# A change to a kernel

A Trainium2 kernel in raw Bass. Each change is traced through the code before it is run; then its result is given, and at the end why.

## The inputs

From the reference program:

~~~python
kernel_name = 'mk_adaln_d1_jaxref_r4_e501ff'
_drawn_inputs = setup_inputs
def setup_inputs(seed: int=0):
    np.random.seed(seed)
    _w = jnp.asarray
    def _L0_attn_setup():
        import jax, jax.numpy as jnp
        import numpy as np
        N_HEAD = 16
        key = jax.random.key(seed)
        k1, k2, k3 = jax.random.split(key, 3)
        B, T, C = (4, 512, 512)
        x = jax.random.normal(k1, (B, T, C), dtype=jnp.float32)
        W_attn = jax.random.normal(k2, (3 * C, C), dtype=jnp.float32) * 0.02
        W_proj = jax.random.normal(k3, (C, C), dtype=jnp.float32) * 0.02
        return {'x': x, 'W_attn': W_attn, 'W_proj': W_proj}
    _L0_attn_in = _L0_attn_setup()
    def _L0_ffn_setup():
        import jax, jax.numpy as jnp
        import numpy as np
        B, P = (32, 64)
        DIMS = [512, 1024, 1024, 512]
        key = jax.random.key(seed)
        ks = jax.random.split(key, 7)
        def lin(k, fan_out, fan_in):
            s = 1.0 / np.sqrt(fan_in)
            return jax.random.uniform(k, (fan_out, fan_in), jnp.float32, -s, s)
        return {'classifier_input': jax.random.normal(ks[0], (B, P, DIMS[0]), jnp.float32), 'W1': lin(ks[1], DIMS[1], DIMS[0]), 'b1': jax.random.uniform(ks[2], (DIMS[1],), jnp.float32, -0.02, 0.02), 'W2': lin(ks[3], DIMS[2], DIMS[1]), 'b2': jax.random.uniform(ks[4], (DIMS[2],), jnp.float32, -0.02, 0.02), 'W3': lin(ks[5], DIMS[3], DIMS[2]), 'b3': jax.random.uniform(ks[6], (DIMS[3],), jnp.float32, -0.02, 0.02)}
    _L0_ffn_in = _L0_ffn_setup()
    _L0_c = _w((lambda *s: np.random.randn(*s).astype(np.float32) * 0.05)(8, 512))
    _L0_wmod = _w((lambda *s: np.random.randn(*s).astype(np.float32) * 0.05)(512, 6 * 512) * 512 ** (-0.5))
    _d = {'L0_attn_x': _L0_attn_in['x'], 'L0_attn_W_attn': _L0_attn_in['W_attn'], 'L0_attn_W_proj': _L0_attn_in['W_proj'], 'L0_ffn_W1': _L0_ffn_in['W1'], 'L0_ffn_b1': _L0_ffn_in['b1'], 'L0_ffn_W2': _L0_ffn_in['W2'], 'L0_ffn_b2': _L0_ffn_in['b2'], 'L0_ffn_W3': _L0_ffn_in['W3'], 'L0_ffn_b3': _L0_ffn_in['b3'], 'L0_c': _L0_c, 'L0_wmod': _L0_wmod}
    _x0 = _d['L0_attn_x']
    _d['L0_attn_x'] = jax.random.normal(jax.random.fold_in(jax.random.key(seed), 1), (8, 512, 512), dtype=_x0.dtype)
    del _x0
    return _d
def setup_inputs(seed=0):
    import zlib
    import numpy as np
    out = dict(_drawn_inputs(seed))
    spreads = {}
    factors = {'L0_attn_W_attn': 8.0,
     'L0_attn_W_proj': 8.0,
     'L0_ffn_W1': 10.56,
     'L0_ffn_b1': 64.0,
     'L0_ffn_b2': 64.0,
     'L0_ffn_b3': 63.723,
     'L0_ffn_W2': 2.973}
    for name, (base, spread) in spreads.items():
        noise = np.random.default_rng([zlib.crc32(name.encode()), seed]).standard_normal(out[name].shape)
        drawn = base * np.exp(spread * noise) if base else spread * noise
        out[name] = jnp.asarray(drawn.astype(out[name].dtype))
    for name, factor in factors.items():
        out[name] = (out[name] * factor).astype(out[name].dtype)
    return out
~~~

## The kernel

This version passes the check below. Parts that the changes do not touch are left out, as marked.

~~~python
from contextlib import ExitStack
import concourse.bass as bass
from concourse import mybir
F32 = mybir.dt.float32
F32R = mybir.dt.float32r
F16 = mybir.dt.float16
BF16 = mybir.dt.bfloat16
ALU = mybir.AluOpType
ACT = mybir.ActivationFunctionType
AX = mybir.AxisListType
P = 128
B, T, C = 8, 512, 512
H, D = 16, 32
F = 1024
NC_ = C // P
NF = F // P
NT = T // P
PAIRS = H // 2
GROUPS = H // 4
UNITS = 5
# ... lines 21 to 24 left out
GATE_FLOOR = 0.25
VW = 3 * D + 1
TERMS = ((0, 0), (0, 1), (1, 0))
def f32(ap):
    return ap.bitcast(F32)
def wait_apart(engine, sem, value, held):
    engine.wait_ge(*held)
    engine.wait_ge(sem, value)
class Memory:
# ... lines 34 to 39 left out
    def sem(self, name):
        return self.ctx.enter_context(self.nc.semaphore(name))
def build(nc, x, wqkv_t, wproj_t, w1_t, b1_c, w2_t, b2_c, w3_t, b3, c_t, wmod, attn_dram, gate_dram, y_dram,
          y2_dram, x2_dram, out):
    with ExitStack() as ctx:
        mem = Memory(nc, ctx)
        ident = mem.sb("ident", [P, P])
# ... lines 47 to 53 left out
SHIFT, SCALE, GATE = range(3)
MOD_LOADS = [(3 * s + j, j) for s in range(2) for j in (SHIFT, SCALE)] + [(3 * s + GATE, s) for s in range(2)]
W_BLOCK = 2 * P
W_ORDER = [0, C, 2 * C, W_BLOCK, C + W_BLOCK, 2 * C + W_BLOCK]
BY_QUERY = ((0, 0, 3, 0), (1, 0, 2, 0), (1, 0, 0, 384), (2, 1, 3, 0), (3, 1, 2, 0), (3, 1, 0, 384),
            (4, 0, 1, 0), (4, 1, 1, 256))
BY_KEY = ((0, 0, 0, 0), (1, 0, 3, 0), (1, 0, 1, 128), (2, 1, 0, 0), (3, 1, 3, 0), (3, 1, 1, 128),
# ... lines 61 to 63 left out
def diagonals(bank, u, by_key):
    first = {t: col if by_key else col + P * t for u2, _, t, col in (BY_KEY if by_key else BY_QUERY) if u2 == u}
    if u in (0, 2):
        at = list(first.values())[0]
        return bank[:, at:at + P]
    if u == 4:
        at = 0 if by_key else P
        return bank[:].rearrange("p (h n) -> p h n", h=2)[:, :, at:at + P]
    at = min(first.values())
# ... lines 73 to 75 left out
TURN, QK, V = "turn", "qk", "v"
def qk(f):
    return [(QK, f, c) for c in range(NC_)]
# ... lines 79 to 81 left out
SEQUENCE = [(TURN, c) for c in range(NC_)] + qk(0) + qk(1) + qk(2) + qk(3) + values(0, 0) + values(0, 1) \
# ... lines 83 to 89 left out
SLOT_ORDER = [(NEXT_FROM + i) % PAIRS for i in range(PAIRS)]
WORK = {p: [[] for _ in range(UNITS)] for p in SLOT_ORDER}
# ... lines 92 to 96 left out
def last_item(item):
    return item[0] == TURN or item[-1] == (NC_ - 1 if item[0] == QK else 1)
def unit_of(item):
    return item if item[0] == TURN else item[:-1]
ORDER = [unit_of(i) for i in SEQUENCE if last_item(i)]
LIN = len(ORDER)
assert LIN % 2 == 0
def attention(nc, mem, x, wqkv_t, c_t, wmod, ident, mod_cols, attn_dram, gate_dram):
# ... lines 105 to 109 left out
    silu = mem.sb("silu", [P, NC_, B])
# ... lines 111 to 116 left out
    mod_now = mem.sb("mod_now", [P, 2 * NC_])
    full = mem.sb("full", [P, 2, T])
    h = mem.sb("h_parts", [P, 2, NC_, T], F32R)
    qk_parts = mem.sb("qk_parts", [P, 2, 2, 2, T], F32R)
    stack = [mem.sb(f"stack{g}", [P, 2, 4, T], F32R) for g in range(GROUPS // 2)]
    with ExitStack() as raw_ctx:
        raw = Memory(nc, raw_ctx).sb("wqkv_raw", [P, NC_, 3 * C])
    stack += [mem.sb(f"stack{g}", [P, 2, 4, T], F32R) for g in range(GROUPS // 2, GROUPS)]
# ... lines 125 to 127 left out
    with ExitStack() as gate_ctx:
        gmem = Memory(nc, gate_ctx)
        sign = gmem.sb("gate_sign", [B, 2, C])
        gates = gmem.sb("gates", [B, 2, C])
    prob = mem.sb("prob", [P, UNITS, 512])
    with ExitStack() as wm_ctx:
        wm = Memory(nc, wm_ctx).sb("wmod_sb", [P, 2, NC_, C])
# ... lines 135 to 138 left out
    o = mem.sb("o_rows", [P, 2, NT, P])
    score_bank, key_bank, lin_bank = mem.banks("score", 2), mem.banks("key_score", 2), mem.banks("lin", 2)
    o_bank, turn_bank = mem.banks("o_bank", 1)[0], mem.banks("turn", 1)[0]
# ... lines 142 to 155 stand in the diff
    key_done, prob_ready, lo_dve, lo_pool, pv_done, o_taken, o_scaled, consts, ones_ready = (
        mem.sem(n) for n in ("key_done", "prob_ready", "lo_dve", "lo_pool", "pv_done", "o_taken", "o_scaled",
                             "consts", "ones_ready"))
    o_out = [mem.sem(f"o_out{g}") for g in range(2)]
# ... lines 160 to 166 stand in the diff
    def w_block(tile, k):
        return tile[:, :, W_ORDER[k]:W_ORDER[k] + W_BLOCK]
    def w_ready(f):
        at = (f % 2) * C + f // 2 * P
        return 1 + max(k for k, first in enumerate(W_ORDER) if first <= at < first + W_BLOCK)
    def load_mod(engine, i):
        column, half = MOD_LOADS[i]
        engine.dma_start(wm[:, half], wmod.rearrange("(c p) n -> p c n", p=P)[:, :, column * C:(column + 1) * C])\
# ... lines 175 to 180 stand in the diff
        place = ORDER.index((V, g, t))
        return max([NT * o[1] + o[2] + 1 for i, o in enumerate(ORDER[:place]) if o[0] == V and (place - i) % 2 == 0],
                   default=0)
    def unit_no(b, p, u):
        return PAIRS * UNITS * b + UNITS * p + u
    def behind(b, p, lag, first):
        if p < lag:
            return None if first else (b - 1, p - lag + PAIRS)
        return (b, p - lag) if p - lag < PAIRS else None
    def work(b, p, u, more):
# ... lines 191 to 195 left out
        return late + [(b + 1 if p >= NEXT_FROM else b, item) for item in WORK[p][u]]
    def before_first():
        return [item for p in range(NEXT_FROM, PAIRS) for step in WORK[p] for item in step]
# ... lines 199 to 207 left out
    with nc.Block() as block:
        @block.sync
        def _(sp):
            def load_x(n):
                for t in range(NT):
# ... lines 213 to 224 stand in the diff
            for g in range(2):
                sp.sem_inc(o_out[g], 16)
            load_x(0)
# ... lines 228 to 246 stand in the diff
                        after_item(n, item)
                    done = behind(b, p, 4, first)
                    if u == 1 and done and done[1] % 2:
# ... lines 250 to 255 left out
            for g in range(2):
                sp.wait_ge(o_out[g], 16 + 16 * B * GROUPS // 2)
            sp.wait_ge(gates_out, 16)
        @block.gpsimd
        def _(pool):
            nc.gpsimd.memset(minus_half[:], -0.5).then_inc(consts, 1)
            nc.gpsimd.memset(ident[:], 0.0).then_inc(pool_step, 1)
            nc.gpsimd.memset(ident_bf[:], 0.0).then_inc(pool_step, 1)
            nc.gpsimd.memset(mask_qk[:], 0.0).then_inc(pool_step, 1)
            nc.gpsimd.memset(mask_kq[:], 0.0).then_inc(pool_step, 1)
            pool.wait_ge(consts, 1)
            pool.wait_ge(pool_step, 4)
            for m in (ident, ident_bf):
                nc.gpsimd.affine_select(out=m[:], in_=m[:], compare_op=ALU.not_equal, fill=1.0, base=0,
                                        pattern=[[-1, P]], channel_multiplier=1).then_inc(pool_step, 1)
            nc.gpsimd.affine_select(out=mask_qk[:], in_=mask_qk[:], compare_op=ALU.is_ge, fill=MASKED, base=0,
                                    pattern=[[-1, P]], channel_multiplier=1).then_inc(pool_step, 1)
            nc.gpsimd.affine_select(out=mask_kq[:], in_=mask_kq[:], compare_op=ALU.is_ge, fill=MASKED, base=0,
                                    pattern=[[1, P]], channel_multiplier=-1).then_inc(pool_step, 1)
            pool.sem_inc(lo_pool, len(LO_ON_POOL))
            pool.sem_inc(o_scaled, SCALED_CREDITS)
            def ones(g):
                pool.wait_ge(ones_ready, g + 1)
                nc.gpsimd.memset(f32(stack[g][3 * D:3 * D + 2, 1, :, :]), 1.0).then_inc(ones_ready, 1)
# ... lines 280 to 282 left out
            nc.gpsimd.memset(v[:, :, :, 3 * D:VW], 1.0).then_inc(ones_ready, 1)
            ones(0)
            pool.wait_ge(ones_ready, 2)
            inverse_deviation(0)
            def low_part(n, item):
# ... lines 288 to 294 stand in the diff
                g, t = item[1:3]
                hs = slice(g * H // 2, (g + 1) * H // 2)
                rest = full[:, ORDER.index((V, g, t)) % 2, 0:C // 2].rearrange("p (h d) -> p h d", d=D)
                pool.wait_ge(v_mid_ready, v_no(n, g, t) + 1)
                nc.gpsimd.tensor_tensor(v[:, t, hs, 0:D], rest, v[:, t, hs, 2 * D:3 * D], ALU.subtract)\
                    .then_inc(v_split, 1)
            for item in before_first():
                low_part(0, item)
# ... lines 303 to 313 stand in the diff
                        pool.wait_ge(prob_ready, KEY_CREDITS + unit_no(*key, u) + 1)
                        nc.gpsimd.tensor_tensor(prob_lo[:, key[1] % 2, u, :], prob[:, u, :],
                                                prob_hi[:, key[1] % 2, u, :], ALU.subtract).then_inc(lo_pool, 1)
                    done = behind(b, p, 4, first)
                    if u == 0 and done:
# ... lines 319 to 321 left out
                        if q % 2 == 0:
                            pool.wait_ge(o_out[g % 2], 16 + 16 * (GROUPS // 2 * n + g // 2))
                        nc.gpsimd.tensor_tensor(
                            o[:, g % 2, :, q % 2 * 2 * D:(q % 2 + 1) * 2 * D].rearrange("p t (h d) -> p t h d", h=2),
                            o_sum[:, q % 2], o_rcp[:, q % 2].to_broadcast([P, NT, 2, D]), ALU.mult)\
# ... lines 327 to 332 left out
        @block.scalar
        def _(act):
            act.dma_start(cc[:], c_t.rearrange("(c p) b -> p c b", p=P)).then_inc(c_in, 16)
            for i in range(2):
                load_mod(act, i)
            act.sem_inc(prob_ready, KEY_CREDITS)
            act.sem_inc(turn_taken, 1)
            act.sem_inc(max_in[PAIRS - 1], 32)
            def modulate(n, c):
                if c == 0:
# ... lines 343 to 351 stand in the diff
                nc.scalar.copy(qk_parts[:, f // 2 % 2, f % 2, 0, :], lin_bank_of((QK, f))[:]).then_inc(lin_act, 1)
            def v_high_parts(n, g, t):
                def heads(ap):
                    return ap.rearrange("p (h d) -> p h d", d=D)
                hs = slice(g * H // 2, (g + 1) * H // 2)
                nc.scalar.copy(v[:, t, hs, D:2 * D], heads(lin_bank_of((V, g, t))[:, 0:C // 2])).then_inc(lin_act, 1)
                act.wait_ge(lin_taken, LIN_CREDITS + lin_no(n, (V, g, t)) + 1)
                nc.scalar.copy(v[:, t, hs, 2 * D:3 * D], heads(full[:, ORDER.index((V, g, t)) % 2, 0:C // 2]))\
                    .then_inc(v_mid_ready, 1)
            def after_item(n, item, very_first=False):
                if not last_item(item):
                    return
                unit = unit_of(item)
# ... lines 365 to 370 stand in the diff
                elif item[0] == QK:
                    qk_hi(item[1])
                else:
                    v_high_parts(n, item[1], item[2])
            def weights_high(k):
                act.wait_ge(raw_in[k], 16)
# ... lines 377 to 393 stand in the diff
                        bank = key_bank[(UNITS * q + u) % 2]
                        act.wait_ge(key_done, unit_no(n, q, u) + 1)
                        if u == 0:
                            act.wait_ge(pv_done, PV_CREDITS + H * n + 2 * (q - 2) + 2)
                        nc.scalar.activation(prob_hi[:, q % 2, u, :], bank[:], ACT.Exp, scale=SOFTMAX_SCALE,
                                             bias=P_SHIFT)
                        if u in LO_ON_DVE:
                            act.wait_ge(lo_dve, len(LO_ON_DVE) * (PAIRS * n + q) + LO_ON_DVE.index(u) + 1)
                        else:
                            act.wait_ge(lo_pool, len(LO_ON_POOL) * (PAIRS * n + q) + LO_ON_POOL.index(u) + 1)
                        nc.scalar.activation(prob[:, u, :], bank[:], ACT.Exp, scale=SOFTMAX_SCALE, bias=P_SHIFT)\
                            .then_inc(prob_ready, 1)
                    turned = behind(b, p, 1, first)
                    if u == 2 and turned:
                        n, q = turned
                        act.wait_ge(turn_taken, 1 + PAIRS * n + q + 1)
                        for part in range(2):
                            act.dma_start(f32(stack[q // 2][3 * D + part:3 * D + part + 1, 0, 2 * (q % 2):2 * (q % 2) + 2, :]),
# ... lines 412 to 416 left out
        def _(dve):
            dve.sem_inc(lin_taken, LIN_CREDITS)
            dve.sem_inc(v_split, V_CREDITS)
            dve.sem_inc(score_taken, SCORE_CREDITS)
            dve.sem_inc(lo_dve, len(LO_ON_DVE))
            dve.sem_inc(o_taken, O_CREDITS)
# ... lines 423 to 432 left out
            def take_mod(n):
                nc.vector.tensor_copy(mod_now[:], mod_cols[:, 0, :, n]).then_inc(mod_ready, 1)
            def normalise(n, tiles):
                dve.wait_ge(rstd_ready, n + 1)
                for t in tiles:
# ... lines 438 to 444 stand in the diff
                                        f32(qk_parts[:, f // 2 % 2, f % 2, 0, :]), ALU.subtract).then_inc(lin_taken, 1)
            def heads(ap):
                return ap.rearrange("p (h d) -> p h d", d=D)
            def v_rest(n, g, t):
                hs = slice(g * H // 2, (g + 1) * H // 2)
                before = v_before(g, t)
                if before:
                    dve.wait_ge(v_split, V_CREDITS + V_UNITS * n + before)
                rest = heads(full[:, ORDER.index((V, g, t)) % 2, 0:C // 2])
                nc.vector.tensor_tensor(rest, heads(lin_bank_of((V, g, t))[:, 0:C // 2]), v[:, t, hs, D:2 * D],
                                        ALU.subtract).then_inc(lin_taken, 1)
            def after_item(n, item):
                if not last_item(item):
                    return
                if item[0] == TURN:
                    dve.wait_ge(lin_act, lin_no(n, item) + 1)
                    h_high(n, item[1])
                    return
                dve.wait_ge(lin_act, lin_no(n, unit_of(item)) + 1)
                if item[0] == QK:
                    qk_lo(item[1])
                else:
                    v_rest(n, item[1], item[2])
            def weights_low(k):
                dve.wait_ge(w_hi, k + 1)
# ... lines 470 to 493 stand in the diff
            nc.vector.reciprocal(silu[:], silu[:]).then_inc(silu_step, 1)
            dve.wait_ge(silu_step, 2)
            nc.vector.tensor_tensor(silu[:], silu[:], cc[:], ALU.mult).then_inc(silu_step, 1)
# ... lines 497 to 513 stand in the diff
                    dve.wait_ge(o_scaled, PAIRS * n + q + 1)
                parts = o_bank[:, 0:NT * VW].rearrange("p (t w) -> p t w", t=NT)
                nc.vector.tensor_reduce(o_sum[:, q % 2, :, hh, :],
                                        parts[:, :, 0:3 * D].rearrange("p t (k d) -> p t d k", k=3),
                                        axis=AX.X, op=ALU.add)
# ... lines 519 to 526 stand in the diff
                        dve.wait_ge(turn_done, PAIRS * n + q + 1)
                        dve.wait_ge(max_in[(q - 1) % PAIRS], 32 * (n + 1 if q else n))
                        nc.vector.tensor_scalar_mul(max_rows[:, 0, :], turn_bank[0:2 * NT, 0:P], -1.0)\
                            .then_inc(max_hi, 1)
                        dve.wait_ge(max_hi, PAIRS * n + q + 1)
                        nc.vector.scalar_tensor_tensor(
                            out=max_rows[:, 1, :], in0=turn_bank[0:2 * NT, 0:P], scalar=-1.0,
                            in1=f32(max_rows[:, 0, :]), op0=ALU.mult, op1=ALU.subtract).then_inc(turn_taken, 1)
                    weighted = behind(b, p, 3, first)
                    if weighted and u in (2, 4):
                        gather_output(*weighted, u // 2 - 1)
                    if p < PAIRS:
                        bank = score_bank[(UNITS * p + u) % 2]
                        dve.wait_ge(score_done, unit_no(b, p, u) + 1)
                        if u == 4:
                            last = nc.vector.reduce_max(row_max[:, p % 2, :, 1],
                                                        bank[:].rearrange("p (h k) -> p h k", h=2), AX.X)
# ... lines 544 to 548 left out
                    key = behind(b, p, 2, first)
                    if key and u in LO_ON_DVE:
                        dve.wait_ge(prob_ready, KEY_CREDITS + unit_no(*key, u) + 1)
                        nc.vector.tensor_tensor(prob_lo[:, key[1] % 2, u, :], prob[:, u, :],
                                                prob_hi[:, key[1] % 2, u, :], ALU.subtract).then_inc(lo_dve, 1)
                    for n, item in work(b, p, u, more):
                        after_item(n, item)
                    if more and (p, u) in STATS_AT:
                        row_stats(b + 1, (STATS_AT.index((p, u)),))
# ... lines 558 to 560 left out
                    if more and (p, u) in NORM_AT:
                        normalise(b + 1, (NORM_AT.index((p, u)),))
            over_batches(dve, slot)
        @block.tensor
        def _(pe):
# ... lines 566 to 572 stand in the diff
            def qk_terms(n, f, c):
                if f == 0:
                    pe.wait_ge(h_low, NC_ * n + c + 1)
                if isinstance(n, int) and n == 0 and c == 0:
                    pe.wait_ge(w_lo, w_ready(f))
                at = (f % 2) * C + (f // 2) * P
                for k, (wl, hl) in enumerate(TERMS):
                    mm = nc.tensor.matmul(lin_bank_of((QK, f))[:], wqkv[:, wl, c, at:at + P], h[:, hl, c, :],
                                          start=(c == 0 and k == 0), stop=(c == NC_ - 1 and k == 2))
                return mm
            def v_terms(n, g, t, i):
                at = 2 * C + g * C // 2
                if isinstance(n, int) and n == 0 and i == 0:
                    pe.wait_ge(w_lo, 1 + W_ORDER.index(at))
                for c in (2 * i, 2 * i + 1):
                    for k, (wl, hl) in enumerate(TERMS):
                        mm = nc.tensor.matmul(lin_bank_of((V, g, t))[:, 0:C // 2], h[:, hl, c, t * P:(t + 1) * P],
                                              wqkv[:, wl, c, at:at + C // 2],
# ... lines 591 to 598 stand in the diff
                elif item[0] == QK:
                    mm = qk_terms(n, item[1], item[2])
                else:
# ... lines 602 to 631 stand in the diff
                    pe.wait_ge(score_taken, unit_no(b, p, u) + 1)
                    nc.tensor.matmul(diagonals(bank, u, False), ident_bf[:], mask_for(mask_qk, u),
                                     start=True, stop=False, skip_group_check=True)
                if key:
                    bank = key_bank[(UNITS * key[1] + u) % 2]
                    pe.wait_ge(prob_ready, unit_no(*key, u) + 1)
                    nc.tensor.matmul(diagonals(bank, u, True), ident_bf[:], mask_for(mask_kq, u),
                                     start=True, stop=False, skip_group_check=True)
            def scores_by_query(b, p, u):
# ... lines 641 to 646 stand in the diff
                    mm = nc.tensor.matmul(bank[:, col:col + n], rows[:, 0, t * P:(t + 1) * P], rows[:, 1, 0:n],
                                          start=False, stop=True,
                                          skip_group_check=True)
                mm.then_inc(score_done, 1)
            def scores_by_key(b, p, u):
                bank = key_bank[(UNITS * p + u) % 2]
                if u == 0:
                    pe.wait_ge(max_in[p], (64 if p == PAIRS - 1 else 32) + 32 * b)
                for _, hh, t, col in (r for r in BY_KEY if r[0] == u):
                    head, n = 2 * p + hh, T - P * t
                    rows = stack[head // 4][0:3 * D + 2, :, head % 4, :]
                    mm = nc.tensor.matmul(bank[:, col:col + n], rows[:, 1, t * P:(t + 1) * P], rows[:, 0, t * P:T],
                                          start=False, stop=True,
                                          skip_group_check=True)
                mm.then_inc(key_done, 1)
            def weighted_values(b, p, hh):
                head = 2 * p + hh
                if hh == 0:
                    pe.wait_ge(lo_dve, len(LO_ON_DVE) * (PAIRS * b + p + 2))
                    pe.wait_ge(lo_pool, len(LO_ON_POOL) * (PAIRS * b + p + 2))
                    if p % (PAIRS // 2) == 0:
                        pe.wait_ge(v_split, V_CREDITS + V_UNITS * b + NT * (p // (PAIRS // 2) + 1))
                pe.wait_ge(o_taken, O_CREDITS + H * b + head)
                place = {t: (u, col) for u, h2, t, col in BY_KEY if h2 == hh}
                for i in range(NT):
                    for j in range(i + 1):
                        u, col = place[j]
                        at = col + P * (i - j)
                        for part, low in ((prob_hi, 0), (prob_lo, D)):
                            mm = nc.tensor.matmul(o_bank[:, i * VW + low:(i + 1) * VW], part[:, p % 2, u, at:at + P],
                                                  v[:, j, head, low:VW], start=(j == 0 and part is prob_hi),
                                                  stop=(j == i and part is prob_lo))
# ... lines 679 to 691 stand in the diff
                        scores_by_query(b, p, u)
                    if key:
                        scores_by_key(*key, u)
                    turned = behind(b, p, 1, first)
                    if u == 1 and turned:
# ... lines 697 to 699 left out
                        nc.tensor.transpose(turn_bank[0:2 * NT, 0:P],
                                            row_max[:, q % 2].rearrange("p h t -> p (h t)"), ident[:])\
# ... lines 702 to 704 left out
                    weighted = behind(b, p, 3, first)
# ... lines 706 to 708 left out
HB = T // 2
# ... lines 710 to 715 left out
BLOCKS = ((0, 0), (0, 1), (1, 0), (1, 1))
# ... lines 717 to 742 left out
TURNED, PROJ, ROWS = "turned", "proj", "rows"
# ... lines 744 to 752 left out
AUX_NO = {item: i for i, item in enumerate(AUX)}
# ... lines 754 to 761 left out
def mlp(nc, mem, x, attn_dram, gate_dram, y_dram, y2_dram, x2_dram, wproj_t, w1_t, w2_t, w3_t, b1_c, b2_c, b3, ident, mod_cols,
# ... lines 763 to 775 left out
    made = (c11, u2, u3, p1)
# ... lines 777 to 788 left out
    with ExitStack() as expand_ctx:
# ... lines 790 to 794 left out
        at = emem.sb("attn_tiles", [P, NT, C])
# ... lines 796 to 820 left out
    const_in, gb_in = mem.sem("const_in"), mem.sem("gb_in")
    at_in, proj_in = mem.sem("at_in"), mem.sem("proj_in")
    w1_in = [mem.sem(f"w1_in{i}") for i in range(4)]
    w2_in = [mem.sem(f"w2_in{i}") for i in range(5)]
    w3_in = [mem.sem(f"w3_in{i}") for i in range(4)]
    ga_in = [mem.sem(f"ga_in{i}") for i in range(2)]
    x_in = [mem.sem(f"res_in{i}") for i in range(2)]
    x2_out = [mem.sem(f"x2_out{i}") for i in range(2)]
    blk_in = [mem.sem(f"blk_in{i}") for i in range(4)]
    y_out = [mem.sem(f"y_out{i}") for i in range(4)]
    y2_out = [mem.sem(f"y2_out{i}") for i in range(STEPS)]
    late_in = [mem.sem(f"late_in{i}") for i in range(STEPS)]
    xs_in, xs_out = mem.sem("xs_in"), mem.sem("xs_out")
    x2_in = [mem.sem(f"x2_in{i}") for i in range(2)]
    gate_in = [mem.sem(f"gate_in{i}") for i in range(2)]
    out_done = [mem.sem(f"out_done{i}") for i in range(2)]
    (w_sum, w_hi, w_ready, att_hi, att_lo, proj_taken, x2_ready, aggr_done, var_ready, rstd_ready, x_norm, rows_act,
     gb_b3_ready, xs_ready, minus_mean, aux_done, op_hi, op_ready, op_sum, prod_done, p1_done, post_done, relu_done, g_done,
     add_done, y_sum, consts) = (mem.sem(n) for n in (
# ... lines 840 to 851 left out
    def block(n, i):
        if layer(n) > EXPAND:
            return blk[i][:]
        rows, cols = BLOCKS[i]
# ... lines 856 to 882 left out
    with nc.Block() as whole:
        @whole.sync
        def _(sp):
            def load_at(k):
                if k:
                    sp.wait_ge(aux_done, AUX_NO[(TURNED, k - 1, 3)] + 1)
                sp.dma_start(at[:], rows_of(attn_dram, k)).then_inc(at_in, 16)
# ... lines 890 to 928 left out
            def store_sum(n, s):
                sp.wait_ge(y_sum, 4 * (n - B) + SUM_OPS.index(s) + 1)
                src = {2: s3, 4: u2, 1: s2, 6: s4}[s]
# ... lines 932 to 1103 left out
        def _(act):
# ... lines 1105 to 1154 left out
            def relu(n, i):
                bias = (b1_cols, b2_cols)[layer(n)]
                for m in range(4):
                    here = made[i][:, m // 2, m % 2 * HB:m % 2 * HB + HB]
                    src = here
                    if i == C11:
# ... lines 1161 to 1167 left out
                        src = acc["a"][m // 2][:, m % 2 * HB:m % 2 * HB + HB]
# ... lines 1169 to 1185 left out
            def w2_hi(s):
                for half in range(2):
                    c = slice(2 * half, 2 * half + 2)
                    src = w2_whole[s][:, 1, c]
                    if s == 4:
                        act.wait_ge(prod_done, done_no(B - 1, 1, 1) + 1)
                        src = w2_whole[2][:, 0, c]
# ... lines 1193 to 1196 left out
                    elif s == 6:
                        act.wait_ge(prod_done, done_no(B - 1, 5, 1) + 1)
                        src = w2_whole[5][:, 0, c]
# ... lines 1200 to 1301 left out
        def _(dve):
# ... lines 1303 to 1306 left out
            def gate_rows(k, t):
                dve.wait_ge(aux_done, proj_aux(k, t))
                if t == 0:
                    dve.wait_ge(ga_in[k % 2], 16 * (k // 2 + 1))
                if NT * k + t >= 2:
                    dve.wait_ge(x2_ready, NT * k + t - 1)
                nc.vector.tensor_tensor(gated[:, t % 2], aux_bank[AUX_NO[(PROJ, k, t)] % 2][:], ga[:, k % 2], ALU.mult)\
                    .then_inc(proj_taken, 1)
# ... lines 1315 to 1515 left out
            def gate(n, i):
                k = n - CONTRACT * B
                cols = HB * BLOCKS[i][1]
                rows = gb[:, k % 2, cols:cols + HB].unsqueeze(1).broadcast_to([P, 2, HB])
                dst = part(made[i], n, 0).rearrange("p (m n) -> p m n", n=HB)
                src = dst
                if i == C11:
# ... lines 1523 to 1525 left out
                    src = bank_of(n, 3, 0)[:].rearrange("p (m n) -> p m n", n=HB)
# ... lines 1527 to 1529 left out
            def add_gated(n, i):
# ... lines 1531 to 1533 left out
                rows, cols = BLOCKS[i]
# ... lines 1535 to 1558 left out
            def expand(n):
                k = n
                rows, turn, last = k + 1 < B, k + 2 < B, k == B - 1
# ... lines 1562 to 1703 left out
        def _(pe):
# ... lines 1705 to 1711 left out
            def turn_attention(k, c):
                bank = aux_bank[AUX_NO[(TURNED, k, c)] % 2]
# ... lines 1714 to 1716 left out
                for t in range(NT):
                    mm = nc.tensor.transpose(bank[:, t * P:(t + 1) * P], at[:, t, c * P:(c + 1) * P], ident[:])
                mm.then_inc(aux_done, 1)
            def project(k, t):
                bank = aux_bank[AUX_NO[(PROJ, k, t)] % 2]
# ... lines 1722 to 1726 left out
                for c in range(NC_):
                    for i, (wl, dl) in enumerate(TERMS):
                        mm = nc.tensor.matmul(bank[:], turned[:, dl, c, t * P:(t + 1) * P], wproj[:, wl, c, :],
                                              start=(c == 0 and i == 0), stop=(c == NC_ - 1 and i == 2))
                mm.then_inc(aux_done, 1)
            def turn_rows(k, c):
                bank = aux_bank[AUX_NO[(ROWS, k, c)] % 2]
# ... lines 1734 to 1736 left out
                for t in range(NT):
                    mm = nc.tensor.transpose(bank[:, t * P:(t + 1) * P], xn[:, t, c * P:(c + 1) * P], ident[:])
# ... lines 1739 to 1762 left out
            def product(n, s):
# ... lines 1764 to 1768 left out
                for m in range(M_TILES[where]):
# ... lines 1770 to 1773 left out
                    for c in range(tiles):
                        for i, (wl, dl) in enumerate(TERMS):
# ... lines 1776 to 1778 left out
                            if where == CONTRACT:
                                mm = nc.tensor.matmul(dst, data[:, dl, c, cols], w3[s][:, wl, c, :],
                                                      start=begin, stop=end, skip_group_check=again)
                            else:
                                w = (w1, w2)[where][s]
                                mm = nc.tensor.matmul(dst, w[:, wl, c, cols], data[:, dl, c, :], start=begin, stop=end,
# ... lines 1785 to 1820 left out
~~~

## The check

Each version is built for the chip and then run in the instruction-level simulator with its race detector on. The run must end, and the outputs must be finite and agree with the reference within bounds. A version can fail by a data race, a semaphore race, a deadlock, NaN or inf, wrong values, a read of memory that it has not written, or a refusal by the build. The simulator fills memory that was never written with NaN and refuses most reads of bytes that still belong to an earlier tile. The race detector takes semaphore waits and drains, with what follows from them, as order. Queue order serves between TensorE's matmuls and transposes, except in the row-tile case below; on another engine it does not order a compute instruction's write after an earlier compute instruction's read, whatever the distance. It also counts as data races, when nothing orders them, two engines on one PSUM bank and 32-partition quadrant, reads included; two matmuls from different row tiles of one tiling mode into one bank and quadrant; and two Pool instructions in which different Q7 cores both read or both write the same 16 partitions, the cores being counted from each operand's start partition. A wait on an engine's compute instruction covers its earlier compute instructions. Most reads of SBUF or PSUM bytes last written under another tensor's name are refused, padding included.

## Change 1, to the kernel above

~~~diff
--- before.py
+++ after.py
@@ -142,14 +142,16 @@
     c_in, gates_out = mem.sem("c_in"), mem.sem("gates_out")
     raw_in = [mem.sem(f"raw_in{k}") for k in range(len(W_ORDER))]
     wm_in = [mem.sem(f"wm_in{j}") for j in range(2)]
-    pool_step, exp_done, silu_step, mod_mm, mod_taken, gate_step, w_hi, w_lo = (
-        mem.sem(n) for n in ("pool_step", "exp_done", "silu_step", "mod_mm", "mod_taken", "gate_step", "w_hi", "w_lo"))
+    pool_step, exp_done, silu_step, mod_mm, mod_row, mod_turned, mod_taken, gate_row, gate_step, w_hi, w_lo = (
+        mem.sem(n) for n in ("pool_step", "exp_done", "silu_step", "mod_mm", "mod_row", "mod_turned", "mod_taken",
+                             "gate_row", "gate_step", "w_hi", "w_lo"))
     x_in = [mem.sem(f"x_in{t}") for t in range(NT)]
     aggr_done, var_ready, rstd_ready, x_norm, mod_ready = (
         mem.sem(n) for n in ("aggr_done", "var_ready", "rstd_ready", "x_norm", "mod_ready"))
     lin_done, lin_act, lin_taken, h_low = (mem.sem(n) for n in ("lin_done", "lin_act", "lin_taken", "h_low"))
     v_mid_ready, v_split = (mem.sem(n) for n in ("v_mid_ready", "v_split"))
     stack_in = [mem.sem(f"stack_in{g}") for g in range(GROUPS)]
+    first_stack_in = [mem.sem(f"first_stack_in{j}") for j in range(4)]
     score_done, score_taken, max_hi, turn_done, turn_taken = (
         mem.sem(n) for n in ("score_done", "score_taken", "max_hi", "turn_done", "turn_taken"))
     max_in = [mem.sem(f"max_in{p}") for p in range(PAIRS)]
@@ -160,7 +162,7 @@
     LIN_CREDITS, SCORE_CREDITS, KEY_CREDITS, PV_CREDITS, SCALED_CREDITS, V_CREDITS = 2, 2, 2, 4, 2, 2
     O_CREDITS = 1
     STACK_DMAS = 3 * 4
-    MOD_STEPS, GATE_STEPS = 2, 10
+    MOD_STEPS, GATE_STEPS = 2, 8
     V_UNITS = 2 * NT
     def lin_no(n, unit):
         return LIN * n + ORDER.index(unit)
@@ -175,6 +177,10 @@
             .then_inc(wm_in[half], 16)
     def lin_bank_of(unit):
         return lin_bank[ORDER.index(unit) % 2]
+    def turn_bank_of(n, c):
+        return score_bank[c - 2] if n == 0 and c >= 2 else lin_bank_of((TURN, c))
+    def full_of(n, c):
+        return o[:, c - 2].rearrange("p t n -> p (t n)") if n == 0 and c >= 2 else full[:, c % 2, :]
     def v_no(n, g, t):
         return V_UNITS * n + NT * g + t
     def v_before(g, t):
@@ -213,12 +219,21 @@
                     sp.dma_start(xt[:, t, :], x[n, t * P:(t + 1) * P, :]).then_inc(x_in[t], 16)
             def load_stack(n, g):
                 sp.wait_ge(lin_taken, LIN_CREDITS + lin_no(n, (QK, 2 * g + 1)) + 1)
-                for block_row, (q_part, k_part) in enumerate(((0, 0), (1, 0), (0, 1))):
+                if n == 0 and g == 0:
                     for j in range(4):
-                        src = f32(qk_parts[32 * j:32 * j + 32, g % 2, :, :, :]).rearrange("p s l n -> p (s l) n")
-                        step = 2 + k_part - q_part
-                        sp.dma_start(f32(stack[g][32 * block_row:32 * block_row + 32, :, j, :]),
-                                     src[:, q_part:q_part + step + 1:step, :]).then_inc(stack_in[g], 16)
+                        for block_row in range(3):
+                            load_rows(g, block_row, j, first_stack_in[j])
+                    sp.sem_inc(stack_in[0], 16 * STACK_DMAS)
+                    return
+                for block_row in range(3):
+                    for j in range(4):
+                        load_rows(g, block_row, j, stack_in[g])
+            def load_rows(g, block_row, j, arrived):
+                q_part, k_part = ((0, 0), (1, 0), (0, 1))[block_row]
+                src = f32(qk_parts[32 * j:32 * j + 32, g % 2, :, :, :]).rearrange("p s l n -> p (s l) n")
+                step = 2 + k_part - q_part
+                sp.dma_start(f32(stack[g][32 * block_row:32 * block_row + 32, :, j, :]),
+                             src[:, q_part:q_part + step + 1:step, :]).then_inc(arrived, 16)
             def after_item(n, item):
                 if item[0] == QK and item[1] % 2 and last_item(item):
                     load_stack(n, item[1] // 2)
@@ -228,19 +243,17 @@
             for k, first in enumerate(W_ORDER):
                 sp.dma_start(w_block(raw, k), wqkv_t.rearrange("(c p) n -> p c n", p=P)[:, :, first:first + W_BLOCK])\
                     .then_inc(raw_in[k], 16)
-            for step in (1, 2):
-                sp.wait_ge(mod_mm, step)
-                for half in range(2):
-                    load_mod(sp, 2 * step + half)
-                for item in before_first():
-                    if item[0] == QK and item[1] // 2 == step - 1:
-                        after_item(0, item)
+            for half in range(2):
+                sp.wait_ge(mod_mm, half + 1)
+                load_mod(sp, 2 + half)
+            for item in before_first():
+                after_item(0, item)
             def slot(b, p, first, more):
                 if p == 0 and more:
                     wait_apart(sp, lin_done, lin_no(b, (TURN, NC_ - 1)) + 1, (o_out[0], 16))
                     load_x(b + 1)
                 for u in range(UNITS):
-                    if first and (p, u) == (1, 3):
+                    if first and (p, u) == (2, 0):
                         sp.wait_ge(gate_step, GATE_STEPS)
                         sp.dma_start(gate_dram.rearrange("b (g n) -> b g n", g=2), gates[:]).then_inc(gates_out, 16)
                     for n, item in work(b, p, u, more):
@@ -288,7 +301,7 @@
                 if item[0] == TURN:
                     c = item[1]
                     pool.wait_ge(lin_taken, LIN_CREDITS + lin_no(n, item) + 1)
-                    nc.gpsimd.tensor_tensor(h[:, 1, c, :], full[:, c % 2, :], f32(h[:, 0, c, :]), ALU.subtract)\
+                    nc.gpsimd.tensor_tensor(h[:, 1, c, :], full_of(n, c), f32(h[:, 0, c, :]), ALU.subtract)\
                         .then_inc(h_low, 1)
                 if item[0] != V or not last_item(item):
                     return
@@ -303,11 +316,32 @@
             pool.wait_ge(h_low, NC_)
             pool.wait_ge(v_split, V_CREDITS + sum(item[0] == V and last_item(item) for item in before_first()))
             ones(1)
-            pool.wait_ge(w_lo, len(W_ORDER))
-            for g in range(GROUPS // 2, GROUPS):
-                ones(g)
-            pool.wait_ge(ones_ready, 1 + GROUPS)
+            pool.wait_ge(ones_ready, 3)
+            def make_gate(g):
+                made = 4 * g
+                pool.wait_ge(gate_row, g + 1)
+                if g == 0:
+                    pool.wait_ge(mod_turned, 2)
+                nc.gpsimd.tensor_scalar(sign[:, g], gates[:, g], 0.0, 0.5, ALU.is_ge, ALU.subtract)\
+                    .then_inc(gate_step, 1)
+                pool.wait_ge(gate_step, made + 1)
+                nc.gpsimd.tensor_tensor(gates[:, g], gates[:, g], sign[:, g], ALU.mult).then_inc(gate_step, 1)
+                pool.wait_ge(gate_step, made + 2)
+                nc.gpsimd.tensor_scalar(gates[:, g], gates[:, g], GATE_FLOOR / 2, 4.0, ALU.max, ALU.mult)\
+                    .then_inc(gate_step, 1)
+                pool.wait_ge(gate_step, made + 3)
+                nc.gpsimd.tensor_tensor(gates[:, g], gates[:, g], sign[:, g], ALU.mult).then_inc(gate_step, 1)
             def slot(b, p, first, more):
+                if first and p == 2:
+                    for g in range(2):
+                        make_gate(g)
+                if first and p == 1:
+                    pool.wait_ge(w_lo, len(W_ORDER))
+                    pool.wait_ge(v_split, V_CREDITS + sum(item[0] == V and last_item(item)
+                                                          for item in before_first() + sum(WORK[0], [])))
+                    for g in range(GROUPS // 2, GROUPS):
+                        ones(g)
+                    pool.wait_ge(ones_ready, 1 + GROUPS)
                 for u in range(UNITS):
                     key = behind(b, p, 2, first)
                     if key and u in LO_ON_POOL:
@@ -343,9 +377,9 @@
                     act.wait_ge(mod_ready, n + 1)
                 if c < 2:
                     act.wait_ge(v_split, V_CREDITS - 1 + c + V_UNITS * n)
-                if c >= 2:
+                elif n:
                     act.wait_ge(h_low, NC_ * n + c - 1)
-                nc.scalar.activation(full[:, c % 2, :], lin_bank_of((TURN, c))[:], ACT.Identity,
+                nc.scalar.activation(full_of(n, c), turn_bank_of(n, c)[:], ACT.Identity,
                                      scale=mod_now[:, NC_ + c:NC_ + c + 1], bias=mod_now[:, c:c + 1])\
                     .then_inc(lin_act, 1)
             def qk_hi(f):
@@ -365,6 +399,9 @@
                 if item[0] == QK and item[1] % 2 == 0 and not (very_first and item[1] < 4):
                     g = item[1] // 2
                     act.wait_ge(stack_in[(g - 2) % GROUPS], 16 * STACK_DMAS * (n + 1 if g >= 2 else n))
+                    if n == 0 and g == 2:
+                        for j in range(4):
+                            act.wait_ge(first_stack_in[j], 16 * 3)
                 act.wait_ge(lin_done, lin_no(n, unit) + 1)
                 if item[0] == TURN:
                     modulate(n, item[1])
@@ -377,17 +414,34 @@
                 nc.scalar.copy(w_block(wqkv[:, 0], k), w_block(raw, k)).then_inc(w_hi, 1)
             act.wait_ge(c_in, 16)
             nc.scalar.activation(silu[:], cc[:], ACT.Exp, scale=-1.0).then_inc(exp_done, 1)
-            for k in range(3):
-                weights_high(k)
+            def take_rows(s):
+                for j in range(2):
+                    act.wait_ge(mod_mm, 2 * s + j + 1)
+                    nc.scalar.copy((gates, sign)[s][:, j], key_bank[j][0:B, :]).then_inc(mod_row, 1)
+            def take_gate(g):
+                act.wait_ge(mod_mm, 4 + g + 1)
+                if g == 0:
+                    act.wait_ge(mod_turned, 1)
+                nc.scalar.copy(gates[:, g], key_bank[g][0:B, :]).then_inc(gate_row, 1)
+            take_rows(0)
+            weights_high(0)
             for item in before_first():
                 after_item(0, item, very_first=True)
+                if item == (TURN, 1):
+                    weights_high(1)
                 if item == (TURN, NC_ - 1):
-                    for k in range(3, len(W_ORDER)):
+                    for k in range(2, len(W_ORDER)):
                         weights_high(k)
             def slot(b, p, first, more):
                 if first and p == 2:
                     act.wait_ge(gates_out, 16)
                 for u in range(UNITS):
+                    if first and (p, u) == (0, 2):
+                        take_rows(1)
+                        for half in range(2):
+                            load_mod(act, 4 + half)
+                    if first and p == 1 and u in (1, 3):
+                        take_gate(u // 2)
                     key = behind(b, p, 2, first)
                     if key:
                         n, q = key
@@ -438,7 +492,7 @@
                     nc.vector.tensor_scalar(xt[:, t, :], xt[:, t, :], mean_var[:, t, 0:1], rstd[:, t:t + 1],
                                             ALU.subtract, ALU.mult).then_inc(x_norm, 1)
             def h_high(n, c):
-                nc.vector.tensor_scalar(h[:, 0, c, :], lin_bank_of((TURN, c))[:], mod_now[:, NC_ + c:NC_ + c + 1],
+                nc.vector.tensor_scalar(h[:, 0, c, :], turn_bank_of(n, c)[:], mod_now[:, NC_ + c:NC_ + c + 1],
                                         mod_now[:, c:c + 1], ALU.mult, ALU.add).then_inc(lin_taken, 1)
             def qk_lo(f):
                 nc.vector.tensor_tensor(qk_parts[:, f // 2 % 2, f % 2, 1, :], lin_bank_of((QK, f))[:],
@@ -470,24 +524,11 @@
                 nc.vector.tensor_tensor(w_block(wqkv[:, 1], k), w_block(raw, k), f32(w_block(wqkv[:, 0], k)),
                                         ALU.subtract).then_inc(w_lo, 1)
             def take_columns(s):
-                dve.wait_ge(mod_mm, s + 1)
+                dve.wait_ge(mod_turned, s + 1)
                 made = o_bank[:, s * 2 * NC_ * B:(s + 1) * 2 * NC_ * B].rearrange("p (j b) -> p j b", b=B)
                 nc.vector.tensor_copy(mod_cols[:, s, 0:NC_, :], made[:, 0:NC_]).then_inc(mod_taken, 1)
                 nc.vector.tensor_scalar_add(mod_cols[:, s, NC_:2 * NC_, :], made[:, NC_:2 * NC_], 1.0)\
                     .then_inc(mod_taken, 1)
-            def take_gate(g):
-                rows = key_bank[g][0:B, :]
-                dve.wait_ge(mod_mm, 3 + g)
-                nc.vector.tensor_scalar(sign[:, g], rows, 0.0, 0.5, ALU.is_ge, ALU.subtract).then_inc(gate_step, 1)
-                nc.vector.tensor_copy(gates[:, g], rows).then_inc(gate_step, 1)
-                dve.wait_ge(gate_step, 5 * g + 2)
-                nc.vector.scalar_tensor_tensor(out=gates[:, g], in0=gates[:, g], scalar=-1.0, in1=gates[:, g],
-                                               op0=ALU.mult, op1=ALU.max).then_inc(gate_step, 1)
-                dve.wait_ge(gate_step, 5 * g + 3)
-                nc.vector.tensor_scalar(gates[:, g], gates[:, g], GATE_FLOOR, 2.0, ALU.max, ALU.mult)\
-                    .then_inc(gate_step, 1)
-                dve.wait_ge(gate_step, 5 * g + 4)
-                nc.vector.tensor_tensor(gates[:, g], gates[:, g], sign[:, g], ALU.mult).then_inc(gate_step, 1)
             dve.wait_ge(exp_done, 1)
             nc.vector.tensor_scalar_add(silu[:], silu[:], 1.0).then_inc(silu_step, 1)
             dve.wait_ge(silu_step, 1)
@@ -497,17 +538,17 @@
             row_stats(0, range(NT))
             variance(0)
             normalise(0, range(NT))
-            for k in range(3):
-                weights_low(k)
             take_columns(0)
             dve.wait_ge(mod_taken, 2)
             take_mod(0)
+            weights_low(0)
             for item in before_first():
                 after_item(0, item)
+                if item == (TURN, 1):
+                    weights_low(1)
                 if item == (TURN, NC_ - 1):
-                    for k in range(3, len(W_ORDER)):
+                    for k in range(2, len(W_ORDER)):
                         weights_low(k)
-            take_columns(1)
             def gather_output(n, q, hh):
                 dve.wait_ge(pv_done, PV_CREDITS + H * n + 2 * q + hh + 1)
                 if hh == 0:
@@ -519,8 +560,8 @@
                 nc.vector.reciprocal(o_rcp[:, q % 2, :, hh, :], parts[:, :, 3 * D:VW]).then_inc(o_taken, 1)
             def slot(b, p, first, more):
                 for u in range(UNITS):
-                    if first and p == 1 and u in (0, 2):
-                        take_gate(u // 2)
+                    if first and (p, u) == (1, 0):
+                        take_columns(1)
                     turned = behind(b, p, 1, first)
                     if u == 2 and turned:
                         n, q = turned
@@ -566,7 +607,7 @@
             def turn(n, c):
                 if c == 0:
                     pe.wait_ge(x_norm, NT * (n + 1))
-                bank = lin_bank_of((TURN, c))
+                bank = turn_bank_of(n, c)
                 for t in range(NT):
                     mm = nc.tensor.transpose(bank[:, t * P:(t + 1) * P], xt[:, t, c * P:(c + 1) * P], ident[:])
                 return mm
@@ -591,8 +632,9 @@
                                               start=(c == 0 and k == 0), stop=(c == NC_ - 1 and k == 2))
                 return mm
             def do_item(n, item):
-                if item[0] == TURN or item[-1] == 0:
-                    place = ORDER.index(unit_of(item))
+                if n == 0 and item in (qk(0)[0], qk(1)[0]):
+                    pe.wait_ge(lin_taken, LIN_CREDITS + item[1] + 1)
+                elif (item[0] == TURN or item[-1] == 0) and not (n == 0 and item[0] == TURN):
                     pe.wait_ge(lin_taken, lin_no(n, unit_of(item)) + 1)
                 if item[0] == TURN:
                     mm = turn(n, item[1])
@@ -602,30 +644,40 @@
                     mm = v_terms(n, *item[1:])
                 if last_item(item):
                     mm.then_inc(lin_done, 1)
-            def mod_columns(s):
+            def mod_rows(s):
                 for j in (SHIFT, SCALE):
                     pe.wait_ge(wm_in[j], 16 * (s + 1))
+                    if s:
+                        pe.wait_ge(mod_row, 2 * (s - 1) + j + 1)
+                    for c in range(NC_):
+                        mm = nc.tensor.matmul(key_bank[j][0:B, :], silu[:, c, :], wm[:, j, c, :],
+                                              start=(c == 0), stop=(c == NC_ - 1))
+                    mm.then_inc(mod_mm, 1)
+            def mod_columns(s):
+                rows = (gates, sign)[s]
+                for j in (SHIFT, SCALE):
+                    pe.wait_ge(mod_row, 2 * s + j + 1)
                     for block in range(NC_):
                         at = ((s * 2 + j) * NC_ + block) * B
-                        for c in range(NC_):
-                            mm = nc.tensor.matmul(o_bank[:, at:at + B], wm[:, j, c, block * P:(block + 1) * P],
-                                                  silu[:, c, :], start=(c == 0), stop=(c == NC_ - 1))
-                mm.then_inc(mod_mm, 1)
+                        mm = nc.tensor.transpose(o_bank[:, at:at + B], rows[:, j, block * P:(block + 1) * P],
+                                                 ident[0:B, 0:B])
+                mm.then_inc(mod_turned, 1)
             def gate_rows(g):
                 pe.wait_ge(wm_in[g], 16 * 3)
+                pe.wait_ge(mod_row, 2 + g + 1)
                 for c in range(NC_):
                     mm = nc.tensor.matmul(key_bank[g][0:B, :], silu[:, c, :], wm[:, g, c, :],
                                           start=(c == 0), stop=(c == NC_ - 1))
                 mm.then_inc(mod_mm, 1)
             pe.sem_inc(pv_done, PV_CREDITS)
+            pe.wait_ge(pool_step, 8)
             pe.wait_ge(silu_step, 3)
+            mod_rows(0)
             mod_columns(0)
-            pe.wait_ge(pool_step, 8)
-            for item in before_first():
+            first_items = before_first()
+            first_items[NC_:3 * NC_] = [item for pair in zip(qk(0), qk(1)) for item in pair]
+            for item in first_items:
                 do_item(0, item)
-                if item == (QK, 1, NC_ - 1):
-                    pe.wait_ge(mod_taken, MOD_STEPS)
-                    mod_columns(1)
             def masks(b, p, u, key):
                 if p < PAIRS:
                     bank = score_bank[(UNITS * p + u) % 2]
@@ -641,6 +693,8 @@
                 bank = score_bank[(UNITS * p + u) % 2]
                 if u == 0:
                     pe.wait_ge(stack_in[p // 2], 16 * STACK_DMAS * (b + 1))
+                if b == 0 and p < 2 and u in (0, 2):
+                    pe.wait_ge(first_stack_in[2 * p + u // 2], 16 * 3)
                 for _, hh, t, col in (r for r in BY_QUERY if r[0] == u):
                     head, n = 2 * p + hh, P * (t + 1)
                     rows = stack[head // 4][0:3 * D, :, head % 4, :]
@@ -679,13 +733,19 @@
                 mm.then_inc(pv_done, 1)
             def slot(b, p, first, more):
                 if first and p == 2:
-                    pe.wait_ge(gate_step, GATE_STEPS)
-                    pe.wait_ge(ones_ready, 1 + GROUPS)
+                    pe.wait_ge(gate_row, 2)
+                    pe.wait_ge(ones_ready, 3)
                 if first and p == 3:
                     pe.wait_ge(mod_taken, 2 * MOD_STEPS)
+                if first and p == 6:
+                    pe.wait_ge(ones_ready, 1 + GROUPS)
                 for u in range(UNITS):
-                    if first and p == 0 and u in (2, 4):
-                        gate_rows(u // 2 - 1)
+                    if first and (p, u) == (0, 1):
+                        mod_rows(1)
+                    if first and (p, u) == (0, 4):
+                        mod_columns(1)
+                    if first and p == 1 and u in (0, 2):
+                        gate_rows(u // 2)
                     key = behind(b, p, 2, first)
                     masks(b, p, u, key)
                     if p < PAIRS:
~~~

### Trace

1. The diff, hunk by hunk:
   - Semaphores `mod_row`, `mod_turned`, `gate_row`, `first_stack_in[0..3]` are added.
   - `GATE_STEPS` goes from 10 to 8.
   - `turn_bank_of` and `full_of` send batch 0's TURN 2 and 3 to `score_bank` and `o`.
   - SP: stack 0's first load goes head by head, wmod loads follow `mod_mm` 1 and 2, and the gate store moves to (2,0).
   - Pool: `full_of` in `low_part`, ones for stacks 2 and 3 at p 1, `make_gate` at p 2.
   - ACT: `take_rows`, `take_gate`, two wmod loads, new weight order.
   - DVE: `take_gate` goes and `take_columns` waits on `mod_turned`.
   - PE: `mod_rows`, transposes in `mod_columns`, interleaved qk(0)/qk(1), new waits.

2. Modulation rows. `mod_rows(0)` puts `silu.T @ wm` into `key_bank[j][0:B, :]`, shape [8,512], one bank. ACT waits `mod_mm` 1, 2 and copies into `gates[:, j]`, giving `mod_row` 1, 2. PE transposes [8,128] blocks with `ident[0:B, 0:B]` into [128,8]. `ident` is ready, since PE now waits `pool_step` 8 first. Columns for s=0 are 0..63 and for s=1 64..127, matching `take_columns`. The operands are legal.

3. Do the wm halves get overwritten early? SP loads half 0 after `mod_mm` 1 and half 1 after 2, each after PE's reads. ACT loads the last pair after `take_rows(1)` waited `mod_mm` 3 and 4. PE waits `wm_in` 16, 32, 48. Each half has one load in flight at a time, so no count is ambiguous.

4. Key banks. `mod_rows(1)` waits `mod_row` 1 and 2, `gate_rows(g)` waits 3+g, and PE at p 2 waits `gate_row` 2. Each PE write into a key bank thus follows ACT's previous read of it.

5. The removed `mod_taken` wait before `mod_columns(1)`: can PE write `o_bank` while DVE still reads s=0? DVE runs `take_columns(0)` before every `h_high`. Pool's h_low waits on `lin_taken` from those, and PE waits `h_low` 4 before qk(0) c=3. A wait on DVE covers its earlier instructions, so slot (0,4) is ordered. The s=1 read is at DVE (1,0), and `weighted_values` starts at p 3 after `mod_taken` 4.

6. Circular waits? PE (0,1) feeds `mod_mm` 3, 4; ACT (0,2) gives `mod_row` 3, 4; PE (0,4) uses them and gives `mod_turned` 2; DVE needs that at (1,0). Gate rows: PE (1,0) and (1,2), ACT (1,1) and (1,3), Pool p 2, SP (2,0), then ACT p 2 waits `gates_out`. PE's entry to p 2 waits only for `gate_row` 2 and `ones_ready` 3. Every wait points backwards.

7. Reuse of `gates` and `sign`. `take_gate(0)` waits `mod_turned` 1, after PE read both halves of `gates`. Pool waits `mod_turned` 2 before overwriting `sign`, and `gate_row` g+1 before reading `gates`. Steps wait at 4g+1, 4g+2, 4g+3, and the total is 8 = `GATE_STEPS`. The value: r·(±0.5) = |r|/2; max with FLOOR/2, times 4, times ±0.5 gives ±max(|r|, FLOOR), as the old code did. `prob` lies over these bytes, but ACT first writes it after `gates_out`.

8. TURN banks in batch 0: c 0, 1 use `lin_bank` and c 2, 3 use `score_bank` 0, 1, all free at the start, so dropping the wait is harmless. qk(0) waits `lin_taken` 3 and qk(1) waits 4: TURN 0 and TURN 1 have been read. DVE waits `lin_act`, so ACT and DVE do not meet on a bank. Masks in slot 0 write `score_bank` on initial credits, but PE has passed `h_low` 4, hence `lin_taken` 6. Ordered.

9. Interleaving qk(0) and qk(1): ORDER indices 4 and 5, banks 0 and 1, so two open groups never share a bank. The f=0 matmul precedes f=1 for each c, so its `h_low` wait serves both. w_ready(1) is 2, and block 1 is split after TURN 1 on ACT and DVE. Unit 4's `lin_done` still comes before unit 5's.

10. `o` as staging: [P,4,128] flattens to 512 columns, matching h. ACT writes, Pool reads, and Pool later writes `o` for outputs from p 4. `pool.wait_ge(h_low, NC_)` closes that write after read. Does `o` share bytes with wm, live until slot 1? wm is 16384 bytes. Lines 135 to 138 are left out; prob_hi and prob_lo appear to stand there, and at 2 bytes each is 2·5·512·2 = 10240, together 20480, so `o` would start beyond wm. That placement is not printed, and some risk remains.

11. First stack load. Each j receives 3 DMAs, count 48. `stack_in[0]` gets 192 at issue and proves nothing about landing, but `scores_by_query` waits `first_stack_in[2p + u//2]` at u 0 and 2: head 0 at u 0, head 1 at u 2, heads 2 and 3 at p 1. BY_QUERY uses hh 0 in u 0, 1 and hh 1 from u 2; u 4 needs both, by then waited. ACT's reuse of `qk_parts` for g=2 waits all four at 48. Batch 1's count 384 still needs its own DMAs.

12. Ones for stacks 2 and 3 start at partition 96, which the check counts from core 0. Pool therefore needs its full-partition writes finished: `v_split` with before_first plus WORK[0] covers slot 0's, and `h_low` 4 came earlier. `w_lo` 6 frees raw. `ones_ready` reaches 5 before Pool continues. PE needs stack 2's ones for key pair 4 at p 6, where it waits 5; stacks 0 and 1 need 3. The added v_split wait counts Pool's own slot 0 increments, so it can be met, unless the left-out part of `work` moves them.

13. `n == 0`, `elif n:` and `b == 0` are bare, while `qk_terms` guards with `isinstance(n, int)`. `over_batches` is left out, so whether n can be a register expression is not visible. If it can, an identity or structural comparison gives False and the general path is taken, which is right; an `==` that builds an expression could go wrong. The printed lines do not settle it.

14. Weighing. No race, cycle or wrong value follows from the printed lines. The riskiest new access is ACT's early write of `o`, with Pool's reads closed by `pool.wait_ge(h_low, NC_)`; next is the early credit on `stack_in[0]`, closed by `first_stack_in`. Left open are the bytes under `o` and symbolic comparisons. The forecast is a pass.

Verdict before the run: it passes the check (chance of passing: 77 in 100).

### Result

The version passed the check. It also gave the right result on a Trainium2 chip.

## Why change 1 passed

A near version failed with a data race:

~~~text
RaceCondition: Serialization hazard (Pool instruction with Q7 core 6 writing SBUF partitions 96-111 then Pool instruction with Q7 core 0 writing SBUF partitions 96-111): the earlier instruction is Pool instruction #39 and engine Pool is only synchronized with Pool instructions through #34 when the current instruction issues; two Q7 cores both reading, or both writing, the same 16 SBUF partitions at the same time can corrupt data and hang the Pool engine (seen on trn2 hardware). Make the Pool engine wait for the earlier instruction's completion before it issues the current one.
Earlier instruction:
[cut]
~~~

From that version to this one:

~~~diff
--- before.py
+++ after.py
@@ -336,6 +336,8 @@
                     for g in range(2):
                         make_gate(g)
-                if first and p == 3:
+                if first and p == 1:
                     pool.wait_ge(w_lo, len(W_ORDER))
+                    pool.wait_ge(v_split, V_CREDITS + sum(item[0] == V and last_item(item)
+                                                          for item in before_first() + sum(WORK[0], [])))
                     for g in range(GROUPS // 2, GROUPS):
                         ones(g)
~~~

The easiest place to break is Pool's late `ones(g)` for stacks 2 and 3. `nc.gpsimd.memset(f32(stack[g][3 * D:3 * D + 2, 1, :, :]), 1.0)` starts at partition 96. Cores are counted from the operand's start, so core 0 writes in 96-111. A full-height V split in `low_part` writes those partitions with core 6. By the message's rule, Pool must wait for the earlier instruction's completion before issuing the later.

The near version entered this block at `p == 3` with only `w_lo`, a count raised by DVE, ahead of the memsets. Its message says Pool was synchronized through #34 while #39 was the earlier writer. The pair is not named by operand. #39 is likely a full-height Pool write of slots 0 to 2, and the later one the memset of stack 2.

The passing version moves the block to `p == 1`, before any `prob_lo` work, and adds `pool.wait_ge(v_split, V_CREDITS + sum(...))` over `before_first() + sum(WORK[0], [])`, so the V splits through slot 0 have completed. `ones(3)` waits for `ones(2)` through `ones_ready` 4, and `pool.wait_ge(ones_ready, 1 + GROUPS)` holds back the full-height writes that follow.

The trace in hindsight. The forecast was right. Step 12 decided it: core 0 at partition 96, the `v_split` wait, and `ones_ready` 5 before Pool continues. Step 10 rested on left-out lines and a guess: the declarations of `prob_hi` and `prob_lo`, and so the 2-byte size and the placement behind "20480", are not printed. Steps 12 and 13 also left `work` and `over_batches` open. The pass settles all three doubts for this build: the bytes under `o`, the reachability of the added wait, and the bare `n == 0` tests. Recounts agree: 192 on `stack_in[0]`, 48 per `first_stack_in[j]`, 8 gate steps, and `lin_taken` 3, 4 and 6.

To carry over. When a Pool write to an operand starting at a high partition is moved among full-height Pool instructions, check that Pool itself waits for the completion of the last one before it, and for the moved write before the next.
